# A change to a kernel

A Trainium2 kernel in raw Bass. Each change is traced through the code before it is run; then its result is given, and at the end why.

## The inputs

From the reference program:

~~~python
kernel_name = 'mk_lm_tower_d2_tok_ids768_r4_c98f64'
~~~

The reference program's inputs, by name, type and shape:

~~~text
x: int32 [8, 256]
mask_BS_i1_0: int32 [8, 256]
L0_tok_emb_word: float32 [8000, 192]
L0_tok_emb_pos: float32 [1024, 192]
L0_tok_emb_ln_s: float32 [192]
L0_tok_emb_ln_b: float32 [192]
L0_tok_Wq: float32 [4, 192, 192]
L0_tok_bq: float32 [4, 192]
L0_tok_Wk: float32 [4, 192, 192]
L0_tok_bk: float32 [4, 192]
L0_tok_Wv: float32 [4, 192, 192]
L0_tok_bv: float32 [4, 192]
L0_tok_Wo: float32 [4, 192, 192]
L0_tok_bo: float32 [4, 192]
L0_tok_ln1_s: float32 [4, 192]
L0_tok_ln1_b: float32 [4, 192]
L0_tok_W1: float32 [4, 192, 768]
L0_tok_b1: float32 [4, 768]
L0_tok_W2: float32 [4, 768, 192]
L0_tok_b2: float32 [4, 192]
L0_tok_ln2_s: float32 [4, 192]
L0_tok_ln2_b: float32 [4, 192]
L0_attn_W_qkv: float32 [192, 576]
L0_attn_W_proj: float32 [192, 192]
L0_attn_b_proj: float32 [192]
L0_attn_temp: float32 [8, 1, 1]
L0_ffn_Wg: float32 [192, 4]
L0_ffn_bg: float32 [4]
L0_ffn_W1: float32 [4, 192, 768]
L0_ffn_b1: float32 [4, 768]
L0_ffn_W2: float32 [4, 768, 192]
L0_ffn_b2: float32 [4, 192]
L1_attn_Wqkv: float32 [192, 576]
L1_attn_Wproj: float32 [192, 192]
L1_attn_bproj: float32 [192]
L1_ffn_W1: float32 [8, 768, 192]
L1_ffn_b1: float32 [8, 768]
L1_ffn_W2: float32 [8, 192, 768]
L1_ffn_b2: float32 [8, 192]
L1_ffn_Wr1: float32 [192, 192]
L1_ffn_br1: float32 [192]
L1_ffn_Wr2: float32 [8, 192]
L1_ffn_br2: float32 [8]
~~~

## The kernel

This version passes the check below. Parts that the changes do not touch are left out, as marked.

~~~python
from contextlib import ExitStack
import numpy as np
import concourse.bass as bass
from concourse import mybir
ALU = mybir.AluOpType
ACT = mybir.ActivationFunctionType
F32, F32R = mybir.dt.float32, mybir.dt.float32r
F16, BF16, I32 = mybir.dt.float16, mybir.dt.bfloat16, mybir.dt.int32
U32 = mybir.dt.uint32
AX = mybir.AxisListType
P = 128
B, S, D, FF = 8, 256, 192, 768
NT = B * S // P
NG, GT = 4, 4
GW = GT * P
D2 = D - P
LAYERS, HEADS, DH, WIN = 4, 12, 16, 64
# ... lines 18 to 22 left out
PAIRS_G = 24
PAIRS = NG * PAIRS_G
PROBS = 6
QKV = 2 * D + D
SLOTS = (((0, 3), (0, 1), (0, 2)), ((0, 2), (0, 3), (0, 1)))
# ... lines 28 to 35 stand in the diff
SLOT = 256
EXPERTS, PICKS = (4, 8), (1, 2)
TILES = tuple((NT * P * k + e * (SLOT - 1)) // SLOT for e, k in zip(EXPERTS, PICKS))
SUBS = tuple(2 * n for n in TILES)
class Sig:
    AHEAD = 32
    def __init__(self, ctx, nc, name, per=0, base=None):
        self.sem, self.per = ctx.enter_context(nc.semaphore(name)), per
        self.base = self.AHEAD if base is None else base
    def start(self, eng):
        eng.sem_inc(self.sem, self.base)
    def at(self, turn, n):
        return self.base + turn * self.per + n
class Chain:
    def __init__(self, ctx, nc, eng, name, alone=None):
        self.alone = alone
        self.eng, self.sem, self.n, self.turn, self.stride, self.base = (
            eng, ctx.enter_context(nc.semaphore(name)), 0, 0, 0, 0)
# ... lines 54 to 57 left out
    def done(self, n):
# ... lines 59 to 64 left out
        self.base, self.n, self.turn, self.stride = self.base + self.n, 0, turn, stride
# ... lines 66 to 70 left out
        self.base, self.n, self.turn, self.stride = self.base + turns * self.stride, 0, 0, 0
def build_tower(nc, a, out, stop=None):
    ctx = ExitStack()
    with ctx:
        def sb(name, shape, dt=F32):
            return ctx.enter_context(nc.sbuf_tensor(name, shape, dt))
        def sig(name, per=0, base=None):
            return Sig(ctx, nc, name, per, base)
# ... lines 79 to 86 left out
        xn = sb("xn", [P, NT, 256])
        hb = sb("hb", [P, NT, D])
        xx = sb("xx", [P, 3, NT * P], F32R)
# ... lines 90 to 138 left out
        pieces = [flat(fbuf[:, 2 * j:2 * j + 2, :], "p a n -> p (a n)").bitcast(BF16)[:, 0:3 * GW]
# ... lines 140 to 182 left out
        bank = [ctx.enter_context(nc.psum_tensor(f"bank{i}", [P, 512], F32)) for i in range(8)]
        BX, BS, BM, BT, BV, BU, BY = [0, 1], [0, 1, 2], [3, 4, 5], [4, 5], [6, 7], [2, 3], [4, 5, 6, 7]
        BO = [2, 3, 4, 5]
        L = LAYERS
# ... lines 187 to 197 left out
        h_ready = sig("h_ready", per=2 * NT, base=2 * NT)
        hb_ready = sig("hb_ready", per=2 * NT, base=2 * NT)
        mv_ready = sig("mv_ready", per=2 * NG, base=NG)
        rstd_ready = sig("rstd_ready", per=2 * NG, base=NG)
        xt_done = sig("xt_done", per=3 * NT)
        xh_ready = sig("xh_ready", per=3 * NT)
        xx_ready = sig("xx_ready", per=3 * NT)
        proj_done = sig("proj_done", per=ITEMS * NG)
# ... lines 206 to 213 stand in the diff
        max_ready = sig("max_ready", per=PAIRS)
        exp_done = sig("exp_done", per=2 * PAIRS)
        pad_ready = sig("pad_ready", per=NT)
        t_done = sig("t_done", per=PAIRS)
        hi_ready, lo_ready = sig("hi_ready", per=PAIRS), sig("lo_ready", per=PAIRS)
        pv_done = sig("pv_done", per=PAIRS)
        att_ready = sig("att_ready", per=NT)
        o_done = sig("o_done", per=NT)
        o_read = sig("o_read", per=NT)
# ... lines 223 to 229 left out
        xn_ready = sig("xn_ready")
# ... lines 231 to 276 left out
        x_rows = nc.dram_tensor("x_rows", (NT * P, 256), F32, kind="Internal").ap()
        y_rows = [nc.dram_tensor(f"y_rows_{s}", ((2 * NT + 1) * P, D), F32, kind="Internal").ap() for s in range(2)]
        qk_rows = [nc.dram_tensor(f"qk_rows_{j}", (2, 2, 3, 3 * DH, 4 * S), BF16, kind="Internal").ap() for j in range(2)]
# ... lines 280 to 282 left out
        def turned(k, t):
            return NT + GT * TURNED.index((k, t // GT)) + t % GT
        def normed(k, t):
# ... lines 286 to 313 stand in the diff
            o = turn_at(t, inside)
            for c in range(2):
                last = nc.tensor.transpose(o[:, c * P:c * P + P],
                                           src[:, t, c * P:c * P + P], ident[:, :])
            last.then_inc(xt_done.sem, 1)
        def pe_turn(pe, it, k, g, read):
            for t in range(GT * g, GT * g + GT):
                if read and t % GT < 2:
                    pe.wait_ge(o_read.sem, o_read.at(it, read - 1 + t % GT))
# ... lines 323 to 326 left out
        def pe_features(o, w, c0, g):
# ... lines 328 to 331 left out
            nc.tensor.matmul(o, lo[:, c], xx[:, 0, tk], start=False, stop=False)
            nc.tensor.matmul(o, second[:, c], xx[:, 1, tk], start=False, stop=False)
            return nc.tensor.matmul(o, second_lo[:, c], xx[:, 1, tk], start=False, stop=True)
        def pe_tokens(o, w, c0, n, t):
            tk, c = slice(t * P, t * P + P), slice(c0, c0 + n)
            hi, lo, second, second_lo = w
            nc.tensor.matmul(o, xx[:, 0, tk], hi[:, c], start=True, stop=False)
            nc.tensor.matmul(o, xx[:, 0, tk], lo[:, c], start=False, stop=False)
            nc.tensor.matmul(o, xx[:, 2, tk], hi[:, c], start=False, stop=False)
            nc.tensor.matmul(o, xx[:, 1, tk], second[:, c], start=False, stop=False)
# ... lines 342 to 351 stand in the diff
            else:
# ... lines 353 to 365 stand in the diff
            return slice(qt * WIN, qt * WIN + D) if banded else slice(0, S)
# ... lines 367 to 375 stand in the diff
                steps[FC * g + 2] = lambda g=g: turn(2, g + 1)
                if g + 2 < NG:
                    steps[FC * g + 3] = lambda g=g: turn(1, g + 2)
# ... lines 379 to 395 stand in the diff
                nc.tensor.matmul(o, ident_bf, mask[:, 2 * b + qt, :].unsqueeze(1).to_broadcast([P, 2, D]),
                                 start=True, stop=False)
            for e in range(2):
                last = nc.tensor.matmul(o[:, e, :], qx[0:ROWS, b % 3, hd + e, qt * P:qt * P + P],
                                        kx[0:ROWS, b % 3, hd + e, ks], start=not banded, stop=e == 1 or not banded)
            last.then_inc(s_done.sem, 1)
        def pe_turn_probs(pe, it, p):
            pe.wait_ge(lo_ready.sem, lo_ready.at(it, p - 1))
            pe.wait_ge(exp_done.sem, exp_done.at(it, 2 * p + 2))
            for e in range(2):
                _, qt, hd = where(2 * p + e)
# ... lines 407 to 410 left out
        def pe_values(pe, it, p):
            b, qt, _ = where(2 * p)
            pe.wait_ge(lo_ready.sem, lo_ready.at(it, p + 1))
            pe.wait_ge(v3_ready.sem, v3_ready.at(it, 4 * (b // 2) + 2 * (b % 2) + 2))
            if p % 6 == 0:
                pe.wait_ge(att_ready.sem, att_ready.at(it, 2 * b + qt - 1))
            for e in range(2):
                hd = (2 * p + e) % HEADS
                o = bank[BV[qt]]
                for c in range(2):
                    w = slice((2 * e + c) * P, (2 * e + c) * P + P)
                    v = v3[:, (b // 2) % 2, 2 * (b % 2) + c, hd, :, :].rearrange("p a d -> p (a d)")
                    o2, o1 = o[:, hd * 32:hd * 32 + 32], o[:, hd * 32 + DH:hd * 32 + 32]
                    nc.tensor.matmul(o2, pth[:, p % 3, w], v[:, 0:32], start=(c == 0), stop=False)
# ... lines 425 to 453 stand in the diff
                pe.wait_ge(o_read.sem, o_read.at(it, t - 3))
                pe_tokens(bank[BO[t % 4]][:, 0:D], w, c0, D, t).then_inc(o_done.sem, 1)
        def pe_out_group(pe, it, w, g):
            for t in range(GT * g, GT * g + GT):
                pe.wait_ge(xx_ready.sem, xx_ready.at(it, turned(1, t) + (3 if t % GT < 2 else 1)))
                if t % GT >= 2:
                    pe.wait_ge(o_read.sem, o_read.at(it, t - 1))
                pe_tokens(bank[BX[t % 2]][:, 0:D], w, 0, D, t).then_inc(o_done.sem, 1)
        def pe_hidden(pe, it, w, w2, sigs, before):
            u_done, f_ready, y_done, y_read = sigs
            for n in range(NG * FC + 2):
                if n in before:
                    before[n]()
                if n < NG * FC:
                    g, c = n // FC, n % FC
                    if c == 0:
                        pe.wait_ge(xx_ready.sem, xx_ready.at(it, turned(2, GT * g + GT - 1) + 1))
# ... lines 471 to 481 left out
        def act_split(act, it, s, t, inside=False):
            act.wait_ge(xt_done.sem, xt_done.at(it, s + 1))
            nc.scalar.activation(xx[:, 0:2, t * P:t * P + P],
                                 turn_at(t, inside)[:, 0:2 * P].rearrange("p (a n) -> p a n", a=2),
                                 ACT.Copy).then_inc(xh_ready.sem, 1)
# ... lines 487 to 489 left out
        def act_qk(act, it, g, i):
            n = 3 * g + i
            act.wait_ge(proj_done.sem, proj_done.at(it, ITEMS * g + i + 1))
            if 2 <= n < 5:
                act.wait_ge(first_pieces.sem, first_pieces.at(it, n - 1))
            elif n >= 5:
                act.wait_ge(next_pieces.sem, next_pieces.at(it, n - 4))
            o = projection_at(g, i)[:, :]
            last = nc.scalar.activation(qf[:, n % 2, :], o, ACT.Identity, bias=bqk[:, i:i + 1], scale=q_scale[:, :])
            if g == 0:
                last = nc.scalar.activation(pieces[i][:, 0, :], o, ACT.Identity, bias=bqk[:, i:i + 1],
                                            scale=q_scale[:, :])
            last.then_inc(qf_ready.sem, 1)
        def act_exp(act, it, u, banded):
            b, qt, hd = where(u)
            tile_no = 2 * b + qt
            act.wait_ge(max_ready.sem, max_ready.at(it, u // 2 + 1))
            back = u - PROBS if hd >= PROBS else u - 2 * HEADS + PROBS
            if back >= 0:
                act.wait_ge(t_done.sem, t_done.at(it, back // 2 + 1))
            if hd == 0:
                act.wait_ge(att_ready.sem, att_ready.at(it, tile_no - 2))
            n = D if banded else S
            c0 = keys(qt, banded).start
            nc.scalar.activation(prob[:, qt, hd % PROBS, c0:c0 + n], scores_at(u // 2, n)[:, u % 2, :],
                                 ACT.Exp, bias=neg_max[:, tile_no % 3, hd:hd + 1], scale=1.0,
                                 accum_out=row_sum[:, tile_no % 3, hd:hd + 1]).then_inc(exp_done.sem, 1)
            if hd == HEADS - 1 and banded:
                nc.scalar.activation(pad_exp[:, tile_no % 3, :], neg_max[:, tile_no % 3, :], ACT.Exp,
                                     bias=neg_in[:, :]).then_inc(pad_ready.sem, 1)
        def act_hi(act, it, p):
            act.wait_ge(t_done.sem, t_done.at(it, p + 1))
# ... lines 522 to 530 stand in the diff
                if p < PAIRS:
                    act_exp(act, it, 2 * p, banded)
                if 0 <= p - 3 < PAIRS:
# ... lines 534 to 545 stand in the diff
                if n in before:
                    before[n]()
                act.wait_ge(u_done.sem, u_done.at(it, n + 1))
                act.wait_ge(y_done.sem, y_done.at(it, n - 3))
                nc.scalar.activation(fbuf[:, n % 4, :], bank[BU[n % 2]][:, :], func,
                                     bias=b1[:, n % FC:n % FC + 1]).then_inc(f_ready.sem, 1)
# ... lines 552 to 570 stand in the diff
            dve.wait_ge(xh_ready.sem, xh_ready.at(it, s + 1))
            ps, tk = turn_at(t, inside), slice(t * P, t * P + P)
            nc.vector.tensor_tensor(xx[:, 2, tk], ps[:, 0:P], xx[:, 0, tk].bitcast(F32), ALU.subtract)
            nc.vector.scalar_tensor_tensor(xx[:, 1, tk], in0=xx[:, 1, tk].bitcast(F32), scalar=lo_rows[:, :],
                                           in1=ps[:, P:2 * P], op0=ALU.mult, op1=ALU.add)\
                .then_inc(xx_ready.sem, 1)
        def dve_pieces(dve, ch, it, i):
            dve.wait_ge(qf_ready.sem, qf_ready.at(it, i + 1))
            x, z = qf[:, i % 2, :], pieces[i]
            ch.link(nc.vector.tensor_tensor(x, x, z[:, 0, :], ALU.subtract))
            ch.link(nc.vector.tensor_copy(z[:, 1, :], x))
            nc.vector.tensor_tensor(z[:, 2, :], x, z[:, 1, :], ALU.subtract).then_inc(first_pieces.sem, 1)
        def dve_v(dve, it, g, i, banded):
            n = 4 * g + i
            dve.wait_ge(proj_done.sem, proj_done.at(it, ITEMS * g + 3 + i + 1))
            dve.wait_ge(v3_ready.sem, v3_ready.at(it, n - 3))
            o = projection_at(g, 3 + i)[:, 0:D]
            if banded:
                nc.vector.tensor_tensor(vf[:, i, :], o, row_bv[:, :], ALU.add).then_inc(vf_ready.sem, 1)
            else:
                nc.vector.tensor_copy(vf[:, i, :], o).then_inc(vf_ready.sem, 1)
        def dve_max(dve, it, p, banded):
            b, qt, hd = where(2 * p)
            t = 2 * b + qt
            dve.wait_ge(s_done.sem, s_done.at(it, p + 1))
# ... lines 596 to 603 left out
        def dve_finish(dve, ch, it, t, step, banded):
            r3, r = t % 3, rs2[:, 1, :]
            if step == 0:
# ... lines 607 to 614 left out
                finish_marks[1] = ch.mark(nc.vector.tensor_reduce(au[:, :, :], ps, AX.X, ALU.add))
            elif step == 1:
                if finish_marks[0]:
                    ch.done(finish_marks[0])
                finish_marks[1] = ch.mark(nc.vector.reciprocal(r, rs2[:, 0, :] if banded else row_sum[:, r3, :]))
            else:
                ch.done(finish_marks[1])
                r = r.unsqueeze(2).to_broadcast([P, HEADS, DH])
                o = xn[:, t, :].rearrange("p (h d) -> p h d", d=DH)
                nc.vector.tensor_tensor(o[:, 0:HEADS, :], au[:, :, :], r, ALU.mult)
# ... lines 625 to 631 stand in the diff
                    dve_v(dve, it, 0, n - 3, banded)
                if n in split:
                    split[n]()
            for p in range(PAIRS + 8):
                if p < PAIRS:
# ... lines 637 to 648 stand in the diff
            for t in range(GT * g, GT * g + GT):
                if hb_n is not None:
                    n = hb_n + t
                else:
                    n = normed(1, t) if half else normed(2, t) - 2 * NT
                dve.wait_ge(hb_ready.sem, hb_ready.at(it, n))
                if half == 0:
                    dve.wait_ge(o_done.sem, o_done.at(it, t + 1))
                    ps, read = bank[BX[t % 2] if hb_n is None else BO[t % 4]], o_read
                else:
                    dve.wait_ge(y_done.sem, y_done.at(it, FC * (g + 1)))
                    ps, read = bank[BY[t % 4]], y_read
                nc.vector.tensor_tensor(h[:, t, 0:D], ps[:, 0:D], hb[:, t, :], ALU.add)\
                    .then_inc(read.sem, 1)
        def dve_stats(dve, ch, it, half, g, read):
            c = []
            for i in range(GT):
                if read:
                    dve.wait_ge(read.sem, read.at(it, GT * g + i + 1))
# ... lines 668 to 675 left out
        def dve_normalise(dve, ch, it, n, g):
            dve.wait_ge(rstd_ready.sem, rstd_ready.at(it, n))
            for t in range(GT * g, GT * g + GT):
# ... lines 679 to 681 left out
                last.then_inc(xn_ready.sem, 1)
# ... lines 683 to 691 left out
        def dve_affine(dve, ch, it, n, g, w):
# ... lines 693 to 699 left out
            for i, t in enumerate(range(GT * g, GT * g + GT)):
# ... lines 701 to 704 left out
                nc.vector.scalar_tensor_tensor(
                    h[:, t, P:2 * P].rearrange("p (a n) -> p a n", a=2), in0=twice(hb[:, t, P:D]),
                    scalar=rstd[:, t, 1:2], in1=twice(ln_b[:, w, P:D]), op0=ALU.mult, op1=ALU.add)                    .then_inc(h_ready.sem, 1)
        def dve_tail(dve, ch, it):
            first = lambda g: NORMED.index((1, g)) + 1
# ... lines 710 to 735 left out
        def pool_hb(pool, it, n, g, row):
            for t in range(GT * g, GT * g + GT):
                pool.wait_ge(h_ready.sem, h_ready.at(it, n + t % GT))
                nc.gpsimd.tensor_tensor(hb[:, t, :], h[:, t, 0:D], row[:, :], ALU.add)\
                    .then_inc(hb_ready.sem, 1)
# ... lines 741 to 758 left out
        def pool_weights(ch, w, c1, c0=0):
            hi, lo, second, second_lo = w
            c = slice(c0, c0 + c1)
            ch.mark(nc.gpsimd.tensor_copy(hi[:, 0:c1], raw[:, 0, c]))
            n = ch.mark(nc.gpsimd.tensor_copy(second[:, 0:c1], raw[:, 1, c]))
            ch.done(n)
            nc.gpsimd.tensor_tensor(lo[:, 0:c1], raw[:, 0, c], hi[:, 0:c1].bitcast(F32), ALU.subtract)
            return nc.gpsimd.tensor_tensor(second_lo[0:D2, 0:c1], raw[0:D2, 1, c],
                                           second[0:D2, 0:c1].bitcast(F32), ALU.subtract)
        def pool_pieces(pool, ch, it, g):
# ... lines 769 to 776 stand in the diff
                ch.link(nc.gpsimd.tensor_tensor(x, x, z[:, 0, :], ALU.subtract))
                ch.link(nc.gpsimd.tensor_copy(z[:, 1, :], x))
# ... lines 779 to 809 stand in the diff
                pool.wait_ge(vf_ready.sem, vf_ready.at(it, n + 1))
                if i == 0:
                    pool.wait_ge(pv_done.sem, pv_done.at(it, PAIRS_G * (g - 1)))
                alone(pool)
                v = [v3[:, g % 2, i, :, a, :] for a in range(3)]
                x = vf[:, i, :].rearrange("p (h d) -> p h d", d=DH)
                r = [vr[:, a, :].rearrange("p (h d) -> p h d", d=DH) for a in range(2)]
# ... lines 817 to 826 left out
        def pe_xc_front(pe, b):
            for i in range(2):
                t = 2 * b + i
                pe.wait_ge(xc_qk_ready.sem, xc_qk_ready.at(0, 2 * (b - 1) + i + 1))
                pe_tokens(bank[3 + i][:, 0:2 * D], wa, 0, 2 * D, t).then_inc(xc_qk_done.sem, 1)
# ... lines 832 to 936 left out
        def dve_xc_out(dve, b):
            dve.wait_ge(xc_o_done.sem, xc_o_done.at(0, b + 1))
            for i in range(2):
                t = 2 * b + i
                dve.wait_ge(hb_ready.sem, hb_ready.at(LAYERS, normed(2, t) - 2 * NT))
# ... lines 942 to 966 left out
        def sp_rows(sp, m):
            x = x_rows.rearrange("(t p) d -> p t d", p=P)
            for g in range(NG):
                tg = slice(GT * g, GT * g + GT)
                sp.wait_ge(xn_ready.sem, xn_ready.at(0, (2 * m + 1) * NT + GT * (g + 1)))
                sp.dma_start(x[:, tg, :], xn[:, tg, :]).then_inc(rows_out.sem, 16)
# ... lines 973 to 1020 left out
        def pool_tiles(pool, m, between):
            first, end = span(m)[0], span(m)[-1] + 1
# ... lines 1023 to 1071 left out
        def pe_tiles(pe, m):
            first, end = span(m)[0], span(m)[-1] + 1
# ... lines 1074 to 1082 left out
            def up(n):
# ... lines 1084 to 1095 left out
                nc.tensor.matmul(o, second_lo[:, w], xx[:, 1, tk], start=False, stop=True).then_inc(e_u_done.sem, 1)
# ... lines 1097 to 1115 left out
        def act_tiles(act, m, func):
            first, end = span(m)[0], span(m)[-1] + 1
# ... lines 1118 to 1124 left out
            def split(G):
# ... lines 1126 to 1147 left out
        def dve_tiles(dve, m):
            first, end = span(m)[0], span(m)[-1] + 1
            def low(G, i):
                dve.wait_ge(e_hi_ready.sem, 2 * G + i + 1)
                rows = slice(0, P if i == 0 else D2)
# ... lines 1153 to 1156 left out
            def split(G):
# ... lines 1158 to 1164 left out
            def finish(G):
                dve.wait_ge(e_y_done.sem, FC * (G + 1))
                dve.wait_ge(e_b2_in[G % 3].sem, 16 * (G // 3 + 1))
                for s in range(2):
                    if G >= 2:
                        dve.wait_ge(e_sent[s].sem, 16 * (G - 1))
                    nc.vector.tensor_tensor(vf[:, 2 * (G % 2) + s, :], bank[BY[2 * (G % 2) + s]][:, 0:D],
                                            row_b2_e[G % 3], ALU.add).then_inc(e_y_ready.sem, 1)
# ... lines 1173 to 1184 left out
        def dve_places(dve, ch, m, firsts):
# ... lines 1186 to 1197 left out
            before = bank[6][:, 0:(NT + 1) * e].rearrange("p (t e) -> p t e", e=e)
# ... lines 1199 to 1240 left out
        def _(sp):
            for dst, src in ((ident, "ident"), (lo_rows, "lo_rows"), (q_scale, "q_scale"),
                             (neg_in, "neg_in"), (pad_keys, "pad_keys")):
                sp.dma_start(dst[:, :], a[src]).then_inc(const_in.sem, 16)
            for k, src in enumerate(("L0_tok_emb_ln_s", "L0_tok_emb_ln_b")):
                dst = (ln_s, ln_b)[k]
                sp.dma_start(dst[:, 1, :], a[src].unsqueeze(0).to_broadcast([P, D])).then_inc(const_in.sem, 16)
            sp.dma_start(hb[:, 0:2, :], a["L0_tok_emb_pos"]).then_inc(const_in.sem, 16)
# ... lines 1249 to 1251 left out
            sp.dma_start(hb[:, 4:6, :], a["window"]).then_inc(mask_in.sem, 16)
# ... lines 1253 to 1264 left out
            with sp.Fori(0, L) as it:
                sp_heads(sp, it, 0)
                sp.wait_ge(wa_ready.sem, wa_ready.at(it, 1))
                sp.wait_ge(h_ready.sem, h_ready.at(it, 0))
# ... lines 1269 to 1271 left out
                for dst, src in ((row_b2[0][:, :], "b2"), (ln_s[:, 0, :], "ln1_s"), (ln_b[:, 0, :], "ln1_b"),
                                 (ln_s[:, 1, :], "ln2_s"), (ln_b[:, 1, :], "ln2_b")):
                    sp.dma_start(dst, a[src][it, :, :].to_broadcast([P, D])).then_inc(rows_y.sem, 16)
                sp.wait_ge(hb_ready.sem, hb_ready.at(it, 0))
# ... lines 1276 to 1279 left out
                sp.wait_ge(proj_done.sem, proj_done.at(it, ITEMS * NG))
                sp.wait_ge(vf_ready.sem, vf_ready.at(it, 4 * NG))
                sp.wait_ge(qf_ready.sem, qf_ready.at(it, 3 * NG))
                load_x(it + 1)
            sp.wait_ge(wa_ready.sem, wa_ready.at(L, 1))
            sp.wait_ge(h_ready.sem, h_ready.at(L, 0))
            for dst, src in ((xc_temp[:, :], "xc_temp"), (xc_mask[:, :, :], "xc_mask"), (xc_wp[:, :, :], "xc_wp"),
                             (prefer[:, :], "prefer"), (br1[:, :], "br1"), (wr2[:, :, :], "wr2"),
                             (row_bg[:, :], "bg"), (row_br2[:, :], "br2")):
                if src in ("bg", "br2"):
                    src = a[src].unsqueeze(0).to_broadcast([P, dst.shape[1]])
                else:
                    src = a[src]
                sp.dma_start(dst, src).then_inc(aux_in.sem, 16)
# ... lines 1294 to 1304 left out
            sp.wait_ge(hb_ready.sem, hb_ready.at(L, 0))
# ... lines 1306 to 1320 left out
            if stop == "tok":
                sp.wait_ge(h_ready.sem, h_ready.at(L, 0))
# ... lines 1323 to 1325 left out
        def _(pool):
# ... lines 1327 to 1343 left out
            for g in range(NG + 1):
                if g < NG:
                    pool_rstd(pool, ch, 0, g + 1 - NG, g, 1e-12)
                if g:
                    if g == 1:
                        pool.wait_ge(mask_ok.sem, 1)
                    if g < 3:
                        pool.sem_inc(hb_ready.sem, (12, 4)[g - 1])
# ... lines 1352 to 1398 left out
            for t in range(NT):
                nc.gpsimd.tensor_tensor(hb[:, t, :], h[:, t, 0:D], row_bo[:, :], ALU.add).then_inc(hb_ready.sem, 1)
# ... lines 1401 to 1406 left out
            pool.wait_ge(proj_done.sem, proj_done.at(L, ITEMS * NG))
# ... lines 1408 to 1414 left out
        def _(act):
            for s in (xh_ready, qf_ready, exp_done, pad_ready, hi_ready, f_ready, xc_qk_ready, xc_v_ready, xc_e_ready, xc_y_ready, r_ready, g2_exp):
                s.start(act)
            act.wait_ge(const_in.sem, 16 * 8)
# ... lines 1419 to 1425 stand in the diff
                act_split(act, L, t, t)
            for b in range(B + 1):
                if b < B:
# ... lines 1429 to 1443 left out
                if g:
                    logits(g - 1)
            logits(NG - 1)
# ... lines 1447 to 1453 stand in the diff
                act_split(act, L + 1, NT + t, t)
            for g in range(NG):
                for s in range(2):
# ... lines 1457 to 1465 left out
        def _(dve):
# ... lines 1467 to 1483 left out
            for t in range(NT):
                qt = t % 2
# ... lines 1486 to 1493 left out
            ch.done(ch.n)
            dve.sem_inc(mask_ok.sem, 1)
            for g in range(NG + 1):
                if g < NG:
                    dve_stats(dve, ch, 0, 0, g, None)
                if g:
                    if g < 3:
                        dve.sem_inc(h_ready.sem, (12, 4)[g - 1])
                    dve_affine(dve, ch, 0, g - NG, g - 1, 1)
            with dve.Fori(0, L) as it:
# ... lines 1504 to 1510 stand in the diff
            dve.wait_ge(aux_in.sem, 16 * 8)
            dve_norm_in(dve, ch, L, 0, 0)
            for b in range(B + 1):
                if b:
                    dve_xc_probs(dve, ch, b - 1)
                if b < B:
# ... lines 1517 to 1521 left out
            dve.sem_inc(xx_ready.sem, NT)
            dve.wait_ge(gates_done.sem, gates_done.at(0, 1))
            ch.link(nc.vector.tensor_tensor(gt[0][:, :, 0:4], bank[4][:, 0:4 * NT].rearrange("p (t n) -> p t n", n=4),
                                            row_bg[:, :].unsqueeze(1).to_broadcast([P, NT, 4]), ALU.add))
# ... lines 1526 to 1528 left out
            for g in range(NG):
                tg = slice(GT * g, GT * g + GT)
                dve_merge(dve, ch, 0, g)
                ch.mark(nc.vector.tensor_tensor(h[:, tg, 0:D], h[:, tg, 0:D], hb[:, tg, :], ALU.add))
            ch.done(ch.n)
            dve.sem_inc(sum_ready.sem, 1)
# ... lines 1535 to 1541 stand in the diff
                        dve_split(dve, L + 1, t, t)
                if g:
                    dve_residual(dve, ch, L, 0, g - 1, 1)
            dve.wait_ge(o_read.sem, o_read.at(L, NT))
            dve_norm_in(dve, ch, L + 1, 1, 1)
            dve.wait_ge(g2_done.sem, g2_done.at(0, NT))
            ch.link(nc.vector.tensor_tensor(gt[0][:, :, :], bank[4][:, 0:8 * NT].rearrange("p (t n) -> p t n", n=8),
                                            row_br2[:, :].unsqueeze(1).to_broadcast([P, NT, 8]), ALU.add))
# ... lines 1550 to 1561 left out
            for g in range(NG):
                dve_merge(dve, ch, 1, g)
                for k in range(2):
                    for t in range(GT * g, GT * g + GT):
                        ch.mark(nc.vector.scalar_tensor_tensor(
                            h[:, t, 0:D], in0=sums(k)[:, t, :], scalar=gm[1 + k][:, t:t + 1], in1=h[:, t, 0:D],
                            op0=ALU.mult, op1=ALU.add))
                    ch.done(ch.n)
                dve.sem_inc(sum_ready.sem, 1)
        @block.tensor
        def _(pe):
            for s in (xt_done, proj_done, s_done, t_done, pv_done, o_done, u_done, y_done, xc_qk_done, xc_v_done,
                      xc_gram_done, xc_kt_done, xc_pt_done, xc_y_done, xc_o_done, gates_done, r_done, g2_done):
                s.start(pe)
            pe.wait_ge(const_in.sem, 16 * 8)
# ... lines 1577 to 1584 stand in the diff
                pe.wait_ge(xx_ready.sem, xx_ready.at(it, GT))
                pe_attention(pe, it, True, wa, beside(first_turn, lambda n: (it, n)), wb)
                pe_out_group(pe, it, wb, 1)
# ... lines 1588 to 1592 left out
            for t in range(NT):
                pe_transpose(pe, L, t, t, xn, xn_ready, 0, t + 1)
            pe.wait_ge(wa_ready.sem, wa_ready.at(L, 1))
            pe.wait_ge(xx_ready.sem, xx_ready.at(L, NT))
# ... lines 1597 to 1607 left out
            for g in range(NG + 2):
                if g < NG:
                    for t in range(GT * g, GT * g + GT):
                        pe.wait_ge(xn_ready.sem, xn_ready.at(0, NT + t + 1))
# ... lines 1612 to 1629 left out
            pe_places(pe, 0)
            pe_tiles(pe, 0)
            for t in range(GT):
                pe_transpose(pe, L, 2 * NT + t, t, xn, xn_ready, 0, 2 * NT + t + 1)
# ... lines 1634 to 1640 stand in the diff
                    for t in range(GT * g, GT * g + GT):
                        pe_transpose(pe, L + 1, t, t, xn, att_ready, L, t + 1)
                if g:
                    pe_out(pe, L, wa, 0, g - 1, lambda t: (L + 1, t + 1))
            for t in range(NT):
                pe_transpose(pe, L + 1, NT + t, t, xn, xn_ready, 0, 3 * NT + t + 1)
            pe.wait_ge(seg_q_ready.sem, seg_q_ready.at(0, 3))
            pe.wait_ge(xx_ready.sem, xx_ready.at(L + 1, 2 * NT))
# ... lines 1649 to 1683 left out
    for qt in range(2):
# ... lines 1685 to 1727 left out
    base = SLOT * (e[None, :] < np.arange(9)[:, None])
# ... lines 1729 to 1752 left out
~~~

## The check

Each version is built for the chip and then run in the instruction-level simulator with its race detector on. The run must end, and the outputs must be finite and agree with the reference within bounds. A version can fail by a data race, a semaphore race, a deadlock, NaN or inf, wrong values, a read of memory that it has not written, or a refusal by the build. The simulator fills memory that was never written with NaN and refuses most reads of bytes that still belong to an earlier tile.

## Change 1, to the kernel above

~~~diff
--- before.py
+++ after.py
@@ -28,8 +28,9 @@
 READS = sum(len(s) for s in SLOTS)
 ROWS = DH * sum(n for _, n in SLOTS[0])
 ITEMS = 7
-AHEAD = 3
-LATE = 70
+STEPS = {0: ("chunk", 0), 2: ("chunk", 1), 4: ("tile", 0), 6: ("tile", 1), 8: ("chunk", 2), 10: ("tile", 2), 12: ("tile", 3),
+         14: ("v", 0), 16: ("v", 1), 18: ("v", 2), 20: ("v", 3)}
+LATE = (70, 72, 74, 76, 78, 80, 82, 84, 86, 88, 90, 92)
 TURNED = ((1, 0), (1, 1), (2, 0), (2, 1), (1, 2), (2, 2), (1, 3), (2, 3))
 NORMED = ((1, 0), (1, 1), (1, 2), (2, 0), (1, 3), (2, 1), (2, 2), (2, 3))
 XC_H, XC_D = 8, 24
@@ -206,8 +207,10 @@
         qf_ready = sig("qf_ready", per=3 * NG)
         first_pieces = sig("first_pieces", per=3, base=0)
         next_pieces = sig("next_pieces", per=3 * (NG - 1), base=0)
-        pieces_out = [sig(f"pieces_out_{j}", per=96 * NG, base=0) for j in range(2)]
-        qk_in = [sig(f"qk_in_{j}", per=16 * READS * len(range(j, B, 3)), base=0) for j in range(3)]
+        first_out = [sig(f"first_out_{i}", per=32, base=0) for i in range(3)]
+        pieces_out = [sig(f"pieces_out_{j}", per=96 * (NG - 1 + j), base=0) for j in range(2)]
+        first_in = [sig(f"first_in_{i}", per=16 * READS, base=0) for i in range(3)]
+        qk_in = [sig(f"qk_in_{j}", per=16 * READS * len(range(j or 3, B, 3)), base=0) for j in range(3)]
         vf_ready = sig("vf_ready", per=4 * NG)
         v3_ready = sig("v3_ready", per=4 * NG)
         s_done = sig("s_done", per=PAIRS)
@@ -286,28 +289,50 @@
             return GT * NORMED.index((k, t // GT)) + t % GT + 1
         def turn_at(t, inside):
             return bank[BM[0] if inside else BX[t % 2]]
-        def late_step(p):
-            i = (p - LATE) // 2
-            if p < LATE or (p - LATE) % 2 or i >= 3 * GT:
-                return None
-            return ("att", i) if i < GT else ("out", i - GT) if i < 2 * GT else ("att", i - GT)
-        def pe_late(pe, it, p, w):
-            if late_step(p) is None:
+        def step(p, banded):
+            g, k = p // PAIRS_G + 1, p % PAIRS_G
+            if banded and p in LATE:
+                i = LATE.index(p)
+                return ("att", "out")[i // GT % 2], i % GT + GT * (i // (2 * GT)), None
+            if g < NG and k in STEPS:
+                kind, i = STEPS[k]
+                if kind != "tile":
+                    return kind, g, i
+                if g + 1 < NG:
+                    return kind, GT * (g + 1) + i, None
+            return None
+        def pe_step(pe, it, p, banded, w, w_out, tile, xx):
+            if step(p, banded) is None:
                 return
-            kind, t = late_step(p)
-            if kind == "att":
-                if t == 0:
-                    pe.wait_ge(vf_ready.sem, vf_ready.at(it, 4 * NG))
-                if t == GT:
-                    pe.wait_ge(o_read.sem, o_read.at(it, GT))
-                pe_transpose(pe, it, turned(1, t), t, xn, att_ready, it, t + 1, True)
+            back = [step(q, banded) for q in range(p) if step(q, banded)]
+            if not back:
+                pe.wait_ge(vf_ready.sem, vf_ready.at(it, 4))
             else:
-                if t == 0:
+                kind, a, b = back[-1]
+                if kind == "chunk":
+                    pe.wait_ge(qf_ready.sem, qf_ready.at(it, 3 * a + b + 1))
+                elif kind == "v":
+                    pe.wait_ge(vf_ready.sem, vf_ready.at(it, 4 * a + b + 1))
+                elif kind == "tile":
+                    pe.wait_ge(xx_ready.sem, xx_ready.at(*xx(a + 1)))
+                elif kind == "att":
+                    pe.wait_ge(xx_ready.sem, xx_ready.at(it, turned(1, a) + 1))
+                else:
+                    pe.wait_ge(o_read.sem, o_read.at(it, a + 1))
+            kind, a, b = step(p, banded)
+            if kind in ("chunk", "v"):
+                if b == 0:
+                    pe.wait_ge(xx_ready.sem, xx_ready.at(*xx(GT * (a + 1))))
+                pe_qkv(pe, it, a, b + 3 * (kind == "v"), w)
+            elif kind == "tile":
+                tile(a, True)
+            elif kind == "att":
+                pe_transpose(pe, it, turned(1, a), a, xn, att_ready, it, a + 1, True)
+            else:
+                if a % GT == 0:
                     pe.wait_ge(wb_ready.sem, wb_ready.at(it, 1))
-                    pe.wait_ge(xx_ready.sem, xx_ready.at(it, turned(1, GT - 1) + 1))
-                else:
-                    pe.wait_ge(o_read.sem, o_read.at(it, t))
-                pe_tokens(bank[BM[0]][:, 0:D], w, 0, D, t).then_inc(o_done.sem, 1)
+                    pe.wait_ge(xx_ready.sem, xx_ready.at(it, turned(1, a + GT - 1) + 1))
+                pe_tokens(bank[BM[0]][:, 0:D], w_out, 0, D, a).then_inc(o_done.sem, 1)
         def pe_transpose(pe, it, s, t, src, ready, turn, n, inside=False):
             pe.wait_ge(ready.sem, ready.at(turn, n))
             pe.wait_ge(xx_ready.sem, xx_ready.at(it, s if inside else s - 1))
@@ -342,10 +367,10 @@
             return nc.tensor.matmul(o, xx[:, 1, tk], second_lo[:, c], start=False, stop=True)
         def projection_at(g, i):
             n = ITEMS * g + i
-            return bank[BM[n % 3 if n < ITEMS + AHEAD else 0]]
+            return bank[BM[n % 3 if n < ITEMS else 0]]
         def pe_qkv(pe, it, g, i, wa):
-            n = ITEMS * g + i
-            proj_read(pe, it, n - (3 if n < ITEMS + AHEAD else 1))
+            if g == 0 and i >= 3:
+                proj_read(pe, it, i - 3)
             o = projection_at(g, i)
             if i < 3:
                 last = pe_features(o[:, :], wa, i * P, g)
@@ -353,13 +378,10 @@
                 last = pe_tokens(o[:, 0:D], wa, 2 * D, D, GT * g + i - 3)
             last.then_inc(proj_done.sem, 1)
         def proj_read(pe, it, n):
-            g, i = n // ITEMS, n % ITEMS
-            if n < 0:
-                return
-            if i < 3:
-                pe.wait_ge(qf_ready.sem, qf_ready.at(it, 3 * g + i + 1))
+            if n < 3:
+                pe.wait_ge(qf_ready.sem, qf_ready.at(it, n + 1))
             else:
-                pe.wait_ge(vf_ready.sem, vf_ready.at(it, 4 * g + i - 3 + 1))
+                pe.wait_ge(vf_ready.sem, vf_ready.at(it, n - 2))
         def where(u):
             return u // (2 * HEADS), u // HEADS % 2, u % HEADS
         def keys(qt, banded):
@@ -367,9 +389,7 @@
         def scores_at(p, n):
             return bank[BS[p % 3]][:, 0:2 * n].rearrange("p (a n) -> p a n", a=2)
         def beside(tile, xx=None):
-            steps = {2 + i: (lambda i=i: (tile(GT + 2 * i), tile(GT + 2 * i + 1))) for i in range((NT - GT) // 2)}
-            steps["xx"] = xx
-            return steps
+            return {2: lambda: (tile(GT), tile(GT + 1)), 4: lambda: (tile(GT + 2), tile(GT + 3)), "tile": tile, "xx": xx}
         def under(turn, out=None):
             steps = {}
             for g in range(NG - 1):
@@ -379,17 +399,13 @@
                     if out:
                         steps[FC * g + 5] = lambda g=g: out(g + 2)
             return steps
-        def next_projection(p):
-            g, k = p // PAIRS_G + 1, p % PAIRS_G
-            i = k // 3 + (AHEAD if g == 1 else 0)
-            if g < NG and k % 3 == 1 and i < ITEMS:
-                return g, i
-            return None
         def pe_scores(pe, it, p, banded):
             b, qt, hd = where(2 * p)
             pe.wait_ge(exp_done.sem, exp_done.at(it, 2 * p - 4))
-            if p % (PAIRS // B) == 0:
-                pe.wait_ge(qk_in[b % 3].sem, qk_in[b % 3].at(it, 16 * READS * (b // 3 + 1)))
+            if b == 0 and qt == 0 and hd % 4 == 0:
+                pe.wait_ge(first_in[hd // 4].sem, first_in[hd // 4].at(it, 16 * READS))
+            elif b and p % (PAIRS // B) == 0:
+                pe.wait_ge(qk_in[b % 3].sem, qk_in[b % 3].at(it, 16 * READS * (b // 3 + (b % 3 > 0))))
             ks = keys(qt, banded)
             o = scores_at(p, ks.stop - ks.start)
             if banded:
@@ -425,29 +441,23 @@
                     nc.tensor.matmul(o1, pth[:, p % 3, w], v[:, 32:48], start=False, stop=False)
                     last = nc.tensor.matmul(o2, ptl[:, p % 2, w], v[:, 0:32], start=False, stop=(c == 1))
             last.then_inc(pv_done.sem, 1)
-        def pe_attention(pe, it, banded, w, before, late=None):
-            for n in range(ITEMS + AHEAD):
-                if n == ITEMS:
-                    pe.wait_ge(xx_ready.sem, xx_ready.at(*before["xx"](2 * GT)))
-                pe_qkv(pe, it, n // ITEMS, n % ITEMS, w)
+        def pe_attention(pe, it, banded, w, before, w_out=None):
+            for n in range(ITEMS):
+                pe_qkv(pe, it, 0, n, w)
                 if n in before:
                     before[n]()
-            pe.wait_ge(xx_ready.sem, xx_ready.at(*before["xx"](NT)))
+            pe.wait_ge(xx_ready.sem, xx_ready.at(*before["xx"](2 * GT)))
             for p in range(PAIRS + 5):
                 if p < PAIRS:
                     pe_scores(pe, it, p, banded)
                 if p >= 5:
                     pe_values(pe, it, p - 5)
                 if p == 3:
-                    pe.wait_ge(qf_ready.sem, qf_ready.at(it, 3 + AHEAD))
+                    pe.wait_ge(qf_ready.sem, qf_ready.at(it, 3))
                     pe.wait_ge(vf_ready.sem, vf_ready.at(it, 4))
                 if 0 <= p - 3 < PAIRS:
                     pe_turn_probs(pe, it, p - 3)
-                if next_projection(p):
-                    g, i = next_projection(p)
-                    pe_qkv(pe, it, g, i, w)
-                if late:
-                    pe_late(pe, it, p, late)
+                pe_step(pe, it, p, banded, w, w_out, before["tile"], before["xx"])
         def pe_out(pe, it, w, c0, g, xt):
             for t in range(GT * g, GT * g + GT):
                 pe.wait_ge(xx_ready.sem, xx_ready.at(*xt(t)))
@@ -522,9 +532,9 @@
             act.wait_ge(pv_done.sem, pv_done.at(it, p - 2))
             nc.scalar.activation(pth[:, p % 3, :], bank[BT[p % 2]][:, :], ACT.Copy).then_inc(hi_ready.sem, 1)
         def act_attention(act, it, banded, split):
-            for n in range(ITEMS + AHEAD):
-                if n % ITEMS < 3:
-                    act_qk(act, it, n // ITEMS, n % ITEMS)
+            for n in range(ITEMS):
+                if n < 3:
+                    act_qk(act, it, 0, n)
                 if n in split:
                     split[n]()
             for p in range(PAIRS + 3):
@@ -534,12 +544,14 @@
                     act_hi(act, it, p - 3)
                 if p < PAIRS:
                     act_exp(act, it, 2 * p + 1, banded)
-                if next_projection(p):
-                    g, i = next_projection(p)
-                    if i < 3:
-                        act_qk(act, it, g, i)
-                if banded and late_step(p) and late_step(p)[0] == "att":
-                    act_split(act, it, turned(1, late_step(p)[1]), late_step(p)[1], True)
+                if step(p, banded):
+                    kind, a, b = step(p, banded)
+                    if kind == "chunk":
+                        act_qk(act, it, a, b)
+                    elif kind == "tile":
+                        split["tile"](a, True)
+                    elif kind == "att":
+                        act_split(act, it, turned(1, a), a, True)
         def act_hidden(act, it, b1, sigs, func, before):
             u_done, f_ready, y_done, y_read = sigs
             for n in range(NG * FC):
@@ -552,19 +564,23 @@
         def dve_turn(dve, it, k, g):
             for t in range(GT * g, GT * g + GT):
                 dve_split(dve, it, turned(k, t), t)
-        def dve_late(dve, ch, it, p):
-            if late_step(p - 1):
-                kind, t = late_step(p - 1)
-                if kind == "att":
-                    dve_split(dve, it, turned(1, t), t, True)
-                else:
-                    dve.wait_ge(hb_ready.sem, hb_ready.at(it, normed(2, t) - 2 * NT))
-                    dve.wait_ge(o_done.sem, o_done.at(it, t + 1))
-                    nc.vector.tensor_tensor(h[:, t, 0:D], bank[BM[0]][:, 0:D], hb[:, t, :], ALU.add)\
+        def dve_step(dve, ch, it, p, banded, tile):
+            if p and step(p - 1, banded):
+                kind, a, b = step(p - 1, banded)
+                if kind == "v":
+                    dve_v(dve, it, a, b, banded)
+                elif kind == "tile":
+                    tile(a, True)
+                elif kind == "att":
+                    dve_split(dve, it, turned(1, a), a, True)
+                elif kind == "out":
+                    dve.wait_ge(hb_ready.sem, hb_ready.at(it, normed(2, a) - 2 * NT))
+                    dve.wait_ge(o_done.sem, o_done.at(it, a + 1))
+                    nc.vector.tensor_tensor(h[:, a, 0:D], bank[BM[0]][:, 0:D], hb[:, a, :], ALU.add)\
                         .then_inc(o_read.sem, 1)
-            if p == LATE + 4 * GT + 2:
+            if banded and p == LATE[2 * GT - 1] + 4:
                 dve_stats(dve, ch, it, 0, 0, o_read)
-            if p == PAIRS + 2:
+            if banded and p == PAIRS + 2:
                 dve.wait_ge(rows_y.sem, rows_y.at(it, 16 * 8))
                 dve_affine(dve, ch, it, NORMED.index((1, 0)) + 1, 0, 0)
         def dve_split(dve, it, s, t, inside=False):
@@ -625,7 +641,7 @@
                 nc.vector.tensor_tensor(o[:, HEADS:, :], au[:, 8:HEADS, :], r[:, 8:HEADS, :], ALU.mult)\
                     .then_inc(att_ready.sem, 1)
         def dve_attention(dve, ch, it, banded, split):
-            for n in range(ITEMS + AHEAD):
+            for n in range(ITEMS):
                 if n < 3:
                     dve_pieces(dve, ch, it, n)
                 elif n < ITEMS:
@@ -637,12 +653,7 @@
                     dve_max(dve, it, p, banded)
                 if 0 <= p - 4 < PAIRS:
                     dve_lo(dve, it, p - 4)
-                if p and next_projection(p - 1):
-                    g, i = next_projection(p - 1)
-                    if i >= 3:
-                        dve_v(dve, it, g, i - 3, banded)
-                if banded:
-                    dve_late(dve, ch, it, p)
+                dve_step(dve, ch, it, p, banded, split["tile"])
                 if p >= 11 and (p - 11) % 6 < 3 and (p - 11) // 6 < NT:
                     dve_finish(dve, ch, it, (p - 11) // 6, (p - 11) % 6, banded)
         def dve_residual(dve, ch, it, half, g, hb_n=None):
@@ -769,8 +780,11 @@
             for i in range(3):
                 n = 3 * g + i
                 pool.wait_ge(qf_ready.sem, qf_ready.at(it, n + 1))
-                for done in pieces_out:
-                    pool.wait_ge(done.sem, done.at(it, 96 * g))
+                if g == 1:
+                    pool.wait_ge(first_out[i].sem, first_out[i].at(it, 32))
+                else:
+                    pool.wait_ge(pieces_out[0].sem, pieces_out[0].at(it, 96 * (g - 1)))
+                pool.wait_ge(pieces_out[1].sem, pieces_out[1].at(it, 96 * g))
                 alone(pool)
                 x, z = qf[:, n % 2, :], pieces[i]
                 ch.link(nc.gpsimd.tensor_copy(z[:, 0, :], x))
@@ -779,31 +793,44 @@
                 nc.gpsimd.tensor_tensor(z[:, 2, :], x, z[:, 1, :], ALU.subtract).then_inc(next_pieces.sem, 1)
                 pool.wait_ge(next_pieces.sem, next_pieces.at(it, n - 2))
         def sp_heads(sp, it, g):
-            for i in range(3):
-                if g == 0:
-                    sp.wait_ge(first_pieces.sem, first_pieces.at(it, i + 1))
-                else:
-                    sp.wait_ge(next_pieces.sem, next_pieces.at(it, 3 * (g - 1) + i + 1))
-                for b in range(2):
-                    for a in range(2):
-                        dst = qk_rows[g % 2][b, a, i, :, :].rearrange("(z r) (h n) -> (r h) z n", r=DH, n=S)
-                        sp.dma_start(dst, pieces[i][64 * a:64 * a + 64, :, b * S:b * S + S])\
-                            .then_inc(pieces_out[b].sem, 16)
-            for b in (2 * g, 2 * g + 1):
-                if b % 2 == 0:
-                    sp.wait_ge(pieces_out[0].sem, pieces_out[0].at(it, 96 * (g + 1)))
-                if b >= 3 and b % 2:
-                    sp.wait_ge(s_done.sem, s_done.at(it, PAIRS // B * (b - 2)))
+            def write(b, i, done):
+                for a in range(2):
+                    dst = qk_rows[g % 2][b % 2, a, i, :, :].rearrange("(z r) (h n) -> (r h) z n", r=DH, n=S)
+                    sp.dma_start(dst, pieces[i][64 * a:64 * a + 64, :, b % 2 * S:b % 2 * S + S]).then_inc(done.sem, 16)
+            def read(b, chunks, done, middle=None):
+                heads = slice(4 * chunks.start, 4 * chunks.stop)
                 for a, dst in enumerate((qx, kx)):
                     first = 0
                     for z, n in SLOTS[a]:
-                        if b % 2 == 0 and a == 1 and first + n == sum(m for _, m in SLOTS[1]):
-                            sp.wait_ge(pieces_out[1].sem, pieces_out[1].at(it, 96 * (g + 1)))
-                        src = qk_rows[g % 2][b % 2, a, :, DH * z:DH * (z + n), :].rearrange("i r n -> r i n")
+                        if middle and a == 1 and z == SLOTS[1][-1][0] and first:
+                            middle()
+                            middle = None
+                        src = qk_rows[g % 2][b % 2, a, chunks, DH * z:DH * (z + n), :].rearrange("i r n -> r i n")
                         rows = slice(DH * first, DH * (first + n))
-                        sp.dma_start(dst[rows, b % 3, :, :].rearrange("r (i h) n -> r i (h n)", i=3), src)\
-                            .then_inc(qk_in[b % 3].sem, 16)
+                        sp.dma_start(dst[rows, b % 3, heads, :].rearrange("r (i h) n -> r i (h n)", h=4), src)\
+                            .then_inc(done.sem, 16)
                         first += n
+            if g == 0:
+                for i in range(3):
+                    sp.wait_ge(first_pieces.sem, first_pieces.at(it, i + 1))
+                    write(0, i, first_out[i])
+                for i in range(3):
+                    sp.wait_ge(first_out[i].sem, first_out[i].at(it, 32))
+                    read(0, slice(i, i + 1), first_in[i])
+                for i in range(3):
+                    write(1, i, pieces_out[1])
+                sp.wait_ge(pieces_out[1].sem, pieces_out[1].at(it, 96))
+                read(1, slice(0, 3), qk_in[1])
+            else:
+                for i in range(3):
+                    sp.wait_ge(next_pieces.sem, next_pieces.at(it, 3 * (g - 1) + i + 1))
+                    for b in range(2):
+                        write(b, i, pieces_out[b])
+                sp.wait_ge(pieces_out[0].sem, pieces_out[0].at(it, 96 * g))
+                read(2 * g, slice(0, 3), qk_in[2 * g % 3],
+                     lambda: sp.wait_ge(pieces_out[1].sem, pieces_out[1].at(it, 96 * (g + 1))))
+                sp.wait_ge(s_done.sem, s_done.at(it, PAIRS // B * (2 * g - 1)))
+                read(2 * g + 1, slice(0, 3), qk_in[(2 * g + 1) % 3])
         def pool_v(pool, ch, it, g):
             for i in range(4):
                 n = 4 * g + i
@@ -1419,7 +1446,7 @@
             with act.Fori(0, L) as it:
                 for t in range(GT):
                     act_split(act, it, t, t)
-                act_attention(act, it, True, beside(lambda t: act_split(act, it, t, t)))
+                act_attention(act, it, True, beside(lambda t, inside=False: act_split(act, it, t, t, inside)))
                 act_turn(act, it, 2, 0)
                 act_hidden(act, it, b1[0], tok_hidden, ACT.Gelu, under(lambda k, g: act_turn(act, it, k, g)))
             for t in range(NT):
@@ -1447,7 +1474,7 @@
             act_tiles(act, 0, ACT.Gelu)
             for t in range(GT):
                 act_split(act, L, 2 * NT + t, t)
-            act_attention(act, L, False, beside(lambda t: act_split(act, L, 2 * NT + t, t)))
+            act_attention(act, L, False, beside(lambda t, inside=False: act_split(act, L, 2 * NT + t, t, inside)))
             for t in range(NT):
                 act_split(act, L + 1, t, t)
             for t in range(NT):
@@ -1504,7 +1531,7 @@
                 ch.enter(it, 512)
                 for t in range(GT):
                     dve_split(dve, it, t, t)
-                dve_attention(dve, ch, it, True, beside(lambda t: dve_split(dve, it, t, t)))
+                dve_attention(dve, ch, it, True, beside(lambda t, inside=False: dve_split(dve, it, t, t, inside)))
                 dve_tail(dve, ch, it)
                 ch.round_up()
             ch.leave(L)
@@ -1535,7 +1562,7 @@
             dve_norm_in(dve, ch, L + 1, 0, None)
             for t in range(GT):
                 dve_split(dve, L, 2 * NT + t, t)
-            dve_attention(dve, ch, L, False, beside(lambda t: dve_split(dve, L, 2 * NT + t, t)))
+            dve_attention(dve, ch, L, False, beside(lambda t, inside=False: dve_split(dve, L, 2 * NT + t, t, inside)))
             for g in range(NG + 1):
                 if g < NG:
                     for t in range(GT * g, GT * g + GT):
@@ -1577,8 +1604,8 @@
             pe.wait_ge(zeroed.sem, 1)
             pe.wait_ge(padded.sem, 1)
             with pe.Fori(0, L) as it:
-                def first_turn(t):
-                    pe_transpose(pe, it, t, t, h, h_ready, it, normed(2, t) - 2 * NT)
+                def first_turn(t, inside=False):
+                    pe_transpose(pe, it, t, t, h, h_ready, it, normed(2, t) - 2 * NT, inside)
                 for t in range(GT):
                     first_turn(t)
                 pe.wait_ge(wa_ready.sem, wa_ready.at(it, 1))
@@ -1634,7 +1661,7 @@
             pe.wait_ge(seg_q_ready.sem, seg_q_ready.at(0, 1))
             pe.wait_ge(xx_ready.sem, xx_ready.at(L, 2 * NT + GT))
             pe_attention(pe, L, False, wb, beside(
-                lambda t: pe_transpose(pe, L, 2 * NT + t, t, xn, xn_ready, 0, 2 * NT + t + 1), lambda n: (L, 2 * NT + n)))
+                lambda t, inside=False: pe_transpose(pe, L, 2 * NT + t, t, xn, xn_ready, 0, 2 * NT + t + 1, inside), lambda n: (L, 2 * NT + n)))
             pe.wait_ge(seg_q_ready.sem, seg_q_ready.at(0, 2))
             for g in range(NG + 1):
                 if g < NG:
~~~

### Trace

**Step 1. Hunks in order.**
- Constants: `AHEAD` and the integer `LATE` give way to the `STEPS` table and a `LATE` tuple 70..92.
- Signals: `first_out[3]` and `first_in[3]` are new. `pieces_out` per becomes 288 and 384, and `qk_in[0]` counts b=3,6.
- `step`/`pe_step` replace `late_step`, `pe_late` and `next_projection`, all on bank 3 (`BM[0]`).
- `projection_at`, `pe_qkv` and `proj_read` rotate banks only for group 0.
- `beside` turns tiles 4..7 early. Tiles 8..15 move into the pair loop.
- `pe_scores` waits on `first_in` and `qk_in`.
- `pe_attention`, `act_attention` and `dve_attention` have 7 leading items.
- `dve_step` replaces `dve_late`.
- `pool_pieces` has new waits, and `sp_heads` is rewritten.
- The `beside` lambdas and `first_turn` take `inside`.

**Step 2. The schedule.** `step` with g = p//24+1 gives: p=0,2,8 chunks of group 1; p=4,6,10,12 tiles 8..11; p=14..20 its four v items. p=24.. gives group 2 with tiles 12..15. p=48.. gives group 3, where `g + 1 < NG` is false, so no tiles. Its last v is at p=68. `LATE` starts at 70: i=0..3 att 0..3, i=4..7 out 0..3, i=8..11 att 4..7. Slots `turned(1, t)` are 16..23 in order, after tile slots 0..15, so the `xt_done` and `xx_ready` sequence is monotone.

**Step 3. Bank 3 reuse.** Could PE write bank 3 before its reader is done? At p=0, `back` is empty and the wait is `vf_ready.at(it, 4)`. Item 6 sits in `BM[6 % 3]` = bank 3 and is read by the fourth v. At p=2 the wait is qf 3·1+0+1=4, at p=6 it is xx 8+1=9, and at p=16 it is vf 5. Att after v 3,3 waits vf 16, out 0 waits xx 20, and att 4 waits o_read 4. Each names the last reader's increment. Items 0..2 of group 0 pass `proj_read` only from i=3, and banks 4 and 5 are released to `BT` by the p==3 waits qf 3 and vf 4, which cover all their group-0 readers.

**Step 4. Banks 0 and 1.** Tiles 4..7 use `BX`. Scores use banks 0..2. `pe.wait_ge(xx_ready.sem, ...before["xx"](2 * GT))` stands between them and covers slots 4..7. Later tiles use `tile(a, True)`, hence bank 3.

**Step 5. Are xx tiles ready for projections?** Group g's chunk 0 waits `xx(GT * (a + 1))`: 8, 12, 16 for a=1,2,3. Group 2 starts at p=24 and tile 11 is turned at p=12. Non-banded, the helper yields (L, 32+n) and slot `2 * NT + t`, the same numbering.

**Step 6. Is the turned source still intact?** Delaying tiles 8..15 exposes their sources. Non-banded reads `xn`, which `dve_finish` overwrites at p=11+6t: t=0 at p=11, t=8 at p=59, t=12 at p=83. Tile 8 is turned at p=4 and tile 15 at p=36, and DVE itself waited `xh_ready` for them, which follows `xt_done`. Banded reads `h`. The late out step writes only h tiles 0..3, at p≥78. No overlap in either case.

**Step 7. Wait cycles among PE, ACT and DVE.** PE p=6 needs tile 8's `xx_ready`, from DVE at p=5. DVE p=5 needs s_done 6 (PE p=5), `dve_lo(1)` (ACT p=4) and `xh_ready` from ACT p=4. PE p=8 needs DVE p=7: s_done 8 was issued, and `dve_lo(3)` needs ACT `act_hi(3)` at p=6, whose t_done 4 precedes PE's step at p=6. That hi waits pv_done 1, issued at PE p=5. At p=16 PE needs vf 5 from DVE p=15, which needs s_done 16 and v3_ready 1. No cycle. The last late att (PE p=92) is handled by ACT at 92 < 99 and DVE at 93 < 104.

**Step 8. qf and pieces.** ACT n=3,4 wait first_pieces 2,3. n=5 at p=8 waits next_pieces 1. Pool for that waits `first_out[0]` 32 and `pieces_out[1]` 96. SP issues the b=1 writes after waiting only on `first_pieces` and `first_out`, so there is no loop back to p=8. Both readers of `pieces[i]` are covered: b=0 by `first_out[i]` (two DMAs, 32), b=1 by 96. For g=2, `pieces_out[0]` has had one group, 96·(g-1)=96, and `pieces_out[1]` two, 192. Turn strides 96·3 and 96·4 match.

**Step 9. qx/kx counts.** READS is 6. `read` issues six DMAs, so `first_in[i]` reaches 96 per turn as waited. `qk_in` targets: b=1,4,7 → 1,2,3; b=2,5 → 1,2; b=3,6 → 1,2. Per-turn counts 2, 3, 2 follow from `range(j or 3, B, 3)`. The `first_in` waits fall at p=0,2,4, before heads 0, 4, 8.

**Step 10. Slot overwrite.** b=3 enters slot 0 after s_done 12·1=12. b=5 enters slot 2 after 36, b=7 slot 1 after 60. b=2 uses slot 2, last read by b=5 of the turn before. b=4 and b=6 have no direct wait. Their read follows `next_pieces` of chunks issued at p=24 and p=48, after scores of b=1 and b=3. The Trainium skill (TensorE page) states that matmuls start and complete in program order, so `proj_done` implies those scores finished. Next turn's slots 0 and 1 follow `first_pieces`, which follows that turn's projection on PE.

**Step 11. DRAM rows.** Are rows read only after landing? The DMA page of the Trainium skill says queue order does not order a dependent DMA and that only the full completion count does. `read(0, ...)` waits `first_out[i]` 32, `read(1, ...)` waits 96, and later `read(2 * g, ...)` waits `pieces_out[0]` 96·g, with the `middle` wait for `pieces_out[1]` 96·(g+1) covering the rows of `read(2 * g + 1, ...)`. The `middle` test compares z with `SLOTS[1][-1][0]` = 0, and all z are 0, so it fires at the second k slot rather than the last. That is only an earlier wait, whose increments come from writes already issued, and it still precedes `read(2 * g + 1`. Reuse of `qk_rows[0]` by group 2 comes after PE waited b=1's reads at p=12; group 3 after b=3's at p=36.

**Step 12. Shapes.** `dst[rows, b % 3, heads, :]` with one chunk is [r,4,256] → r,1,1024. The source is r,1,1024 from a 4·S row. Three chunks give r,3,1024. These match.

**Step 13. DVE tail.** `LATE[2 * GT - 1] + 4` is 84+4=88, the old 70+16+2. Both extra actions keep `banded`. Non-banded passes `w_out=None` and never reaches an out step.

**Step 14. Unseen.** The semaphore total (six more), `alone`, and SP lines 1276 to 1279 are left out, and nothing is inferred from them.

**Step 15. Weighing.** No fault followed to a failure. The riskiest new access is the late turning of `xn` tiles 8..15 while `dve_finish` rewrites `xn`. It is closed by `dve.wait_ge(xh_ready.sem, xh_ready.at(it, s + 1))` preceding those writes on DVE. The unwaited b=4 and b=6 slot reuse is closed through `next_pieces`. The forecast is a pass.

Verdict before the run: it passes the check (chance of passing: 84 in 100).

### Result

The version passed the check. It also gave the right result on a Trainium2 chip.

## Why change 1 passed

A near version failed with a data race:

~~~text
PsumBankConflict: PSUM bank conflict (core 0): PE WRITE(bank0) and the earlier Activation READ(bank0) both use PSUM bank 0, partitions 0-31, and nothing orders them: the earlier instruction is Activation instruction #13 and engine PE is only synchronized with Activation instructions through #12.
Prior Instruction I-3814 : ACT Activation wait:S[xt_done]>=R[Activation_tmp_3811] out=[dt.float32r@xx_set+768:[[6144, 128], [2048, 2], [1, 128]]] in=[dt.float32@bank0_set:[[512, 128], [1, 256]], 0, 1, 0] func=ActivationFunctionType.Copy  update:S[xh_ready]++1
[cut]
~~~

From that version to this one:

~~~diff
--- before.py
+++ after.py
@@ -447,4 +447,5 @@
                 if n in before:
                     before[n]()
+            pe.wait_ge(xx_ready.sem, xx_ready.at(*before["xx"](2 * GT)))
             for p in range(PAIRS + 5):
                 if p < PAIRS:
~~~

The easiest place to break is the handover of banks 0 and 1. In `pe_attention` the `beside` steps at n=2 and n=4 transpose tiles 4 to 7 into `bank[BX[t % 2]]`, and the pair loop then writes scores into `BS`, which holds banks 0, 1 and 2. `pe_scores` at p=0 waits on `exp_done` and `first_in`, which say nothing about ACT's or DVE's reads of the turned tiles. The next wait for an `xx_ready` count of 8 is in `pe_step`, which runs after `pe_scores` in the same trip. The line that closes this is `pe.wait_ge(xx_ready.sem, xx_ready.at(*before["xx"](2 * GT)))` before the loop.

The near version lacks only that line. Its message names PE's write and an ACT Copy reading bank 0 into `xx_set+768`. As 768 is 6·128, that is `act_split` of tile 6. The transpose of tile 7 waits only for `s - 1`, which is 6 and so covers tiles up to 5, so nothing orders tile 6's read before the PE write to bank 0, likely the first score.

The rule comes from the message and from the PSUM page: two engines in one bank and quadrant must be ordered, reads included. The near version on a chip is not run.

The trace in hindsight. The forecast was right. Step 4 decided it: it quotes the wait between the `BX` tiles and the scores, which the near run shows to be needed, though step 15 ranked other places as riskier.

Step 6 is false in "`dve_finish` overwrites at p=11+6t: t=0 at p=11, t=8 at p=59, t=12 at p=83". Those are the trips of step 0. The write of `xn` is the `else` branch, two trips later: p=13, 61 and 85. The conclusion stands, since tile 15 is turned at p=36.

Step 14 left open the semaphore total, `alone` and unprinted SP lines; the pass settles those for this build and the simulator, and the chip run gave the right result.

To carry over. When a loop's lead-in is shortened and PSUM banks pass from one use to another, check that the first new write waits for the last tile's readers in each bank, before that write and not later in the same trip.
